# A change to a kernel

A Trainium2 kernel in Tile for eight cores. Each change is traced through the code before it is run; then its result is given, and at the end why.

## The inputs

From the reference program:

~~~python
kernel_name = 'mk_decoder_preln_d1_seqx_r4_0e44dd'
~~~

The reference program's inputs, by name, type and shape, before any split over the cores:

~~~text
x: bfloat16 [4, 512, 256]
ctx_768: bfloat16 [4, 512, 192]
L0_attn_Wq: bfloat16 [256, 256]
L0_attn_Wk: bfloat16 [256, 256]
L0_attn_Wv: bfloat16 [256, 256]
L0_attn_Wo: bfloat16 [256, 256]
L0_attn_bo: bfloat16 [256]
L0_xattn_Wq: bfloat16 [256, 256]
L0_xattn_bq: bfloat16 [256]
L0_xattn_Wkv: bfloat16 [192, 512]
L0_xattn_bkv: bfloat16 [512]
L0_xattn_Wo: bfloat16 [256, 256]
L0_xattn_bo: bfloat16 [256]
L0_ffn_gate_weight: bfloat16 [8, 256]
L0_ffn_ln_gamma: bfloat16 [256]
L0_ffn_ln_beta: bfloat16 [256]
L0_ffn_wi: bfloat16 [8, 256, 1024]
L0_ffn_wo: bfloat16 [8, 1024, 256]
L0_ffn_conf_w1: bfloat16 [128, 256]
L0_ffn_conf_b1: bfloat16 [128]
L0_ffn_conf_w2: bfloat16 [1, 128]
L0_ffn_conf_b2: bfloat16 [1]
L0_ffn_comp_w: bfloat16 [1, 256]
L0_ffn_comp_b: bfloat16 [1]
~~~

## The kernel

This version passes the check below. Parts that the changes do not touch are left out, as marked.

~~~python
import numpy as np
import ml_dtypes
import concourse.bass as bass
import concourse.tile as tile
from concourse import mybir
BF = mybir.dt.bfloat16
F32 = mybir.dt.float32
F16 = mybir.dt.float16
I32 = mybir.dt.int32
U32 = mybir.dt.uint32
ALU = mybir.AluOpType
ACTF = mybir.ActivationFunctionType
AX = mybir.AxisListType
NH = 16
EPS = 1e-5
NB = 11
ALLC = [list(range(8))]
def input_shard_spec():
    return {
        "x": (("core_a", "core_b"), None, None),
        "ctx_768": (("core_a", "core_b"), None, None),
    }
def host_tables():
# ... lines 24 to 54 left out
    e8 = np.tile(np.arange(8)[None, :], (128, 1))
    tc0 = np.concatenate(
        [np.eye(128), tri, np.ones((128, 128)), mh, 8.0 - e8, np.tile(np.arange(160)[None, :], (128, 1))], axis=1
# ... lines 58 to 65 left out
def kernel(tc, ins, outs):
# ... lines 67 to 78 left out
    ):
        cache = {}
        def t(name, shape, dt=BF):
            if name not in cache:
                cache[name] = sb.tile(shape, dt, name=name)
            return cache[name]
        def psc(shape=(128, 1024), dt=F32):
            return ps.tile(list(shape), dt, name="sc", tag="sc")
        def pm(shape, dt=F32):
            return ps.tile(shape, dt, name="m", tag="m")
        def po(shape, dt=F32):
            return ps.tile(shape, dt, name="o", tag="o")
# ... lines 91 to 142 left out
        wi = t("wi", [128, 8, 2, 1024])
# ... lines 144 to 159 left out
        V = t("V", [128, 4, NH, 17])
# ... lines 161 to 166 left out
        def swap_weights(i, cp_):
            s4 = wqkv[:, i].rearrange("p k (a two) -> p k a two", two=2)
            d4 = wsw[:, i].rearrange("p k (a two) -> p k a two", two=2)
            cp_(d4[:, :, :, 0], s4[:, :, :, 1])
            cp_(d4[:, :, :, 1], s4[:, :, :, 0])
# ... lines 172 to 192 left out
        KT = t("KT", [128, 2, 512])
# ... lines 194 to 197 left out
        def s1_stats(u):
            st = t(f"st1{u}", [128, 2, 6], F32)
            mv = t(f"mv1{u}", [128, 2, 2], F32)
            for i in range(2):
                nc.vector.bn_stats(out=st[:, i], in_=xs[:, u, i])
            for i in range(2):
                nc.vector.bn_aggr(out=mv[:, i], in_=st[:, i])
            rs = t(f"rs1{u}", [128, 2], F32)
            nc.scalar.activation(rs[:], mv[:, :, 1], ACTF.Ln, bias=epsb[:, 0:1])
            nc.scalar.activation(rs[:], rs[:], ACTF.Exp, scale=-0.5)
            return mv, rs
        def s1_norm(u, mv, rs):
            for i in range(2):
                nc.vector.tensor_scalar(
                    out=xn[:, u, i], in0=xs[:, u, i], scalar1=mv[:, i, 0:1], scalar2=rs[:, i : i + 1], op0=ALU.subtract, op1=ALU.mult
                )
        def s1_transpose(u):
            sp = po([128, 2, 128])
            for k in range(2):
                for i in range(2):
                    nc.tensor.matmul(sp[:, k], lhsT=xn[:, u, i, k * 128 : (k + 1) * 128], rhs=sel[:, i], start=(i == 0), stop=(i == 1))
            nc.scalar.copy(xq[:, u], sp[:])
            for i in range(2):
                pt = pm([128, 2, 128], BF)
                for k in range(2):
                    nc.tensor.transpose(pt[:, k], xn[:, u, i, k * 128 : (k + 1) * 128], ident)
                nc.scalar.copy(xnT[:, :, 2 * u : 2 * u + 2, i, :], pt[:].rearrange("p k (a j) -> p k a j", a=2))
        def s1_qproj(u):
            qp = po([128, 2, 2, 128])
            for ct in range(2):
                for s in range(2):
                    w = wqkv[:, 0] if s == 0 else wsw[:, 0]
                    for k in range(2):
                        nc.tensor.matmul(
                            qp[:, ct, s], lhsT=w[:, k, ct * 128 : (ct + 1) * 128], rhs=xq[:, u, k], start=(k == 0), stop=(k == 1)
                        )
            return qp
        def s1_qrope(u, qp):
            tq = wk.tile([128, 2, 2, 128], BF, name="tq")
            nc.vector.tensor_tensor(
                out=tq[:], in0=qp[:], in1=tabq[:, u, None].to_broadcast([128, 2, 2, 128]), op=ALU.mult
            )
            nc.vector.tensor_tensor(out=qr[:, u], in0=tq[:, :, 0], in1=tq[:, :, 1], op=ALU.add)
        def s1_kproj(u, ct, kp):
            for s in range(2):
                w = wqkv[:, 1] if s == 0 else wsw[:, 1]
                for k in range(2):
                    nc.tensor.matmul(
                        kp[:, s],
                        lhsT=w[:, k, ct * 128 : (ct + 1) * 128],
                        rhs=xnT[:, k, 2 * u : 2 * u + 2],
                        start=(k == 0),
                        stop=(k == 1),
                    )
        def s1_krope(u, ct, kp):
            tk = wk.tile([128, 2, 256], BF, name="tk")
            nc.vector.tensor_tensor(out=tk[:], in0=kp, in1=tabk[:, u], op=ALU.mult)
            nc.vector.tensor_tensor(out=KT[:, ct, 256 * u : 256 * u + 256], in0=tk[:, 0], in1=tk[:, 1], op=ALU.add)
        def s1_v(u):
            vp = pm([128, 2, 256])
            for j in range(2):
                for k in range(2):
                    nc.tensor.matmul(vp[:, j], lhsT=xnT[:, k, 2 * u + j], rhs=wqkv[:, 2, k], start=(k == 0), stop=(k == 1))
            nc.scalar.copy(V[:, 2 * u : 2 * u + 2, :, 0:16], vp[:].rearrange("p j (h d) -> p j h d", d=16))
        def g_kv1():
            ks = [pm([128, 2, 256])]
            s1_kproj(1, 0, ks[0])
            yield
            s1_krope(1, 0, ks[0][:])
            ks.append(pm([128, 2, 256]))
            s1_kproj(1, 1, ks[1])
            yield
            s1_krope(1, 1, ks[1][:])
            s1_v(1)
        Pb = t("Pb", [128, 4, 8, 128])
        pcount = [0]
        last_exp = [None]
        rcs = t("rcs", [128, 2, 2, NH], F32)
        def make_chunks(a, u):
            if a == 0:
                kts = [[0]] if u == 0 else [[0, 1], [2]]
                cs = [[(ct, kt, 0)] for g in kts for ct in range(2) for kt in g]
                cs.append([(0, 2 * u + 1, 64), (1, 2 * u + 1, 64)])
            else:
                cs = [[(ct, kt, 0)] for ct in range(2) for kt in range(4)]
            ph = {"a": a, "u": u, "total": sum(len(c) for c in cs) * 8, "n": 0, "O": None}
            return [(ph, c, i == len(cs) - 1) for i, c in enumerate(cs)]
        def scores(chunk):
            ph, c, _ = chunk
# ... lines 287 to 289 left out
            for ct, kt, q0 in c:
                w = 128 - q0
                K, Q = (KT, QTm) if a == 0 else (K2T, Q2m)
                hw = 512 // w
                for h0 in range(0, 8, hw):
                    hn = min(8, hw)
                    nc.tensor.matmul(
                        sc[:, n : n + hn * w],
# ... lines 298 to 302 left out
                    n += hn * w
            return sc
        def expo(chunk, sc):
            ph, c, _ = chunk
            u = ph["u"]
            if c[0][2] == 0:
                P = Pb[:, pcount[0] % 4]
                pcount[0] += 1
                last_exp[0] = nc.scalar.activation(P.rearrange("p h q -> p (h q)"), sc[:], ACTF.Exp, scale=0.25)
                return [P], (P[:, :, 0:64] if ph["a"] == 0 and c[0][1] == 2 * u else None)
            P = Ph[u]
            v = P[:].rearrange("p c h q -> p (c h) q")[:, :, 64:128]
            nc.scalar.activation(v, sc[:].rearrange("p (c q) -> p c q", q=64), ACTF.Exp, scale=0.25)
            return [P[:, 0], P[:, 1]], v
        def cut(v):
            if v is not None:
                n = v.shape[1]
                nc.vector.tensor_tensor(out=v, in0=v, in1=mdiag[:, None, :].to_broadcast([128, n, 64]), op=ALU.mult)
        def pv(chunk, Ps):
            ph, c, _ = chunk
            if ph["O"] is None:
                ph["O"] = po([128, NH, 17])
            Vt = V if ph["a"] == 0 else V2
            for (ct, kt, q0), P in zip(c, Ps):
                for h in range(8):
# ... lines 328 to 336 left out
        def attention(chunks, sides, sides2, late):
            one, two, pending = [], [], []
            done = StopIteration
            scs = [scores(chunks[0]), scores(chunks[1])]
            for i, c in enumerate(chunks):
                Ps, v = expo(c, scs[i])
                one += [f() for f in sides.get(i, [])]
                two += [f() for f in sides2.get(i, [])]
                one = [g for g in one if next(g, done) is not done]
                two = [g for g in two if next(g, done) is not done]
                if i + 2 < len(chunks):
                    scs.append(scores(chunks[i + 2]))
                cut(v)
                pending.append((c, Ps))
                keep_last = v is not None and not c[2]
                while len(pending) > (1 if keep_last else 0):
                    pv(*pending.pop(0))
                two = [g for g in two if next(g, done) is not done]
                late(i)
            for g in one + two:
                run(g)
        def run(g):
            for _ in g:
                pass
        def attn_slow(a, u, mbt):
            O = po([128, NH, 17])
            Vt = V if a == 0 else V2
            for hd in range(NH):
                ct, h = hd // 8, hd % 8
                sp = pm([128, 512])
                if a == 0:
                    nc.tensor.matmul(sp[:], lhsT=QTm[:, u, ct, h, :], rhs=KT[:, ct, :], start=True, stop=True)
                else:
                    nc.tensor.matmul(sp[:], lhsT=Q2m[:, u, ct, h, :], rhs=K2T[:, ct, :], start=True, stop=True)
                ss = wk.tile([128, 512], F32, name="ss", bufs=1)
                if a == 0:
                    nc.vector.tensor_tensor(out=ss[:], in0=sp[:], in1=mbt[:, u, :], op=ALU.add)
                else:
                    nc.vector.tensor_copy(ss[:], sp[:])
                mx = wk.tile([128, 1], F32, name="mx", bufs=1)
                nc.vector.tensor_reduce(out=mx[:], in_=ss[:], axis=AX.X, op=ALU.max)
                nc.vector.tensor_scalar(out=mx[:], in0=mx[:], scalar1=-0.25, scalar2=None, op0=ALU.mult)
                pp = xnT[:, 0].rearrange("p a b j -> p (a b j)")
                nc.scalar.activation(pp, ss[:], ACTF.Exp, scale=0.25, bias=mx[:])
                tp = pm([128, 4, 128], BF)
                for kt in range(4):
                    nc.tensor.transpose(tp[:, kt], pp[:, kt * 128 : (kt + 1) * 128], ident)
                pT = xnT[:, 1].rearrange("p a b j -> p a (b j)")
                nc.vector.tensor_copy(pT, tp[:])
                for kt in range(4):
                    nc.tensor.matmul(O[:, hd, :], lhsT=pT[:, kt], rhs=Vt[:, kt, hd, :], start=(kt == 0), stop=(kt == 3))
            return O
        def g_norm(a, u, getO, wo_i, res_in, res_out):
            if a == 1:
                nc.gpsimd.tensor_tensor(out=x2b[:, u], in0=x2[:, u], in1=bo2[:], op=ALU.add)
            O = getO()
            rc = rcs[:, a, u]
            nc.vector.reciprocal(rc, O[:, :, 16])
            cxh = wk.tile([128, NH, 16], BF, name="cxh")
# ... lines 396 to 398 left out
            yield
            pt = pm([128, 2, 128], BF)
            cf2 = cxh[:].rearrange("p h d -> p (h d)")
            for k in range(2):
                nc.tensor.transpose(pt[:, k], cf2[:, k * 128 : (k + 1) * 128], ident)
            cT = wk.tile([128, 2, 128], BF, name="cT")
            nc.vector.tensor_copy(cT[:], pt[:])
            yield
            yp = pm([128, 256])
            for k in range(2):
                nc.tensor.matmul(yp[:], lhsT=cT[:, k], rhs=w3[:, wo_i, k], start=(k == 0), stop=(k == 1))
            nc.vector.tensor_tensor(out=res_out, in0=yp[:], in1=res_in, op=ALU.add)
        x2 = t("x2", [128, 2, 256], F32)
        x2b = t("x2b", [128, 2, 256], F32)
        x3 = t("x3", [128, 2, 256], F32)
        xb = t("xb", [128, 2, 256], F32)
        colT = t("colT", [128, 26], F32)
        bo2 = t("bo2", [128, 256], F32)
        def g_q2(u):
# ... lines 418 to 423 left out
            yield
            nc.scalar.activation(rs[:], mv[:, 1:2], ACTF.Ln, bias=epsb[:, 0:1])
            nc.scalar.activation(rs[:], rs[:], ACTF.Exp, scale=-0.5)
            yield
            xn2 = wk.tile([128, 256], BF, name="xn2")
# ... lines 429 to 431 left out
            yield
            pt = pm([128, 2, 128], BF)
            for k in range(2):
                nc.tensor.transpose(pt[:, k], xn2[:, k * 128 : (k + 1) * 128], ident)
            xT = wk.tile([128, 2, 128], BF, name="xT")
            nc.vector.tensor_copy(xT[:], pt[:])
            yield
            qp = pm([128, 2, 128])
            for ct in range(2):
                for k in range(2):
# ... lines 442 to 444 left out
            q2 = wk.tile([128, 2, 128], BF, name="q2")
            for ct in range(2):
                nc.vector.tensor_scalar(
                    out=q2[:, ct], in0=qp[:, ct], scalar1=colT[:, 4 + ct : 5 + ct], scalar2=None, op0=ALU.add
                )
            mask8("g", Q2m[:, u, 1], q2[:, 1])
# ... lines 451 to 453 left out
        def g_norm34(u):
# ... lines 455 to 461 left out
            yield
            nc.scalar.activation(rs[:, 0:1], mv[:, 1:2], ACTF.Ln, scale=1.0 + EPS, bias=epsb[:, 1:2])
            nc.scalar.activation(rs[:, 2:3], mv[:, 1:2], ACTF.Ln, bias=epsb[:, 0:1])
            nc.scalar.activation(rs[:, 1:2], rs[:, 0:1], ACTF.Exp, scale=-0.5)
            nc.scalar.activation(rs[:, 3:4], rs[:, 2:3], ACTF.Exp, scale=-0.5)
            yield
            nc.vector.tensor_scalar(
                out=z[:, u], in0=x3[:, u], scalar1=mv[:, 0:1], scalar2=rs[:, 1:2], op0=ALU.subtract, op1=ALU.mult
            )
            yield
            pt = pm([128, 2, 128], BF)
            for k in range(2):
                nc.tensor.transpose(pt[:, k], z[:, u, k * 128 : (k + 1) * 128], ident)
            zT = wk.tile([128, 2, 128], BF, name="zT")
            nc.vector.tensor_copy(zT[:], pt[:])
            yield
            lp = pm([128, 8])
            for k in range(2):
                nc.tensor.matmul(lp[:], lhsT=zT[:, k], rhs=gwg[:, k], start=(k == 0), stop=(k == 1))
            l = t(f"l{u}", [128, 8], F32)
            nc.vector.tensor_tensor(out=l[:], in0=lp[:], in1=gateb[:], op=ALU.add)
            gating(u, l)
        def g_norm34_dve(u):
# ... lines 485 to 492 left out
            xc = wk.tile([128, 256], BF, name="xc", bufs=1)
            nc.vector.tensor_scalar(out=va[:, 0:1], in0=mv[:, 1:2], scalar1=1.0 + EPS, scalar2=EPS * EPS, op0=ALU.mult, op1=ALU.add)
            nc.vector.tensor_scalar(out=va[:, 1:2], in0=mv[:, 1:2], scalar1=EPS, scalar2=None, op0=ALU.add)
            nc.vector.tensor_scalar(out=xc[:], in0=x3[:, u], scalar1=mv[:, 0:1], scalar2=None, op0=ALU.subtract)
            nc.vector.tensor_scalar(
                out=y[:].bitcast(I32), in0=va[:].bitcast(I32), scalar1=-0.5, scalar2=1597463007.0, op0=ALU.mult, op1=ALU.add
            )
            def step():
                nc.vector.tensor_tensor(out=a[:], in0=va[:], in1=y[:], op=ALU.mult)
                nc.vector.scalar_tensor_tensor(out=a[:], in0=a[:], scalar=-0.5, in1=y[:], op0=ALU.mult, op1=ALU.mult)
                nc.vector.scalar_tensor_tensor(out=y[:], in0=a[:], scalar=1.5, in1=y[:], op0=ALU.add, op1=ALU.mult)
            step()
            yield
            pt = pm([128, 2, 128], BF)
            for k in range(2):
                nc.tensor.transpose(pt[:, k], xc[:, k * 128 : (k + 1) * 128], ident)
            zT = wk.tile([128, 2, 128], BF, name="zT")
            nc.vector.tensor_copy(zT[:], pt[:])
            step()
            step()
            yield
            lp = pm([128, 8])
            for k in range(2):
                nc.tensor.matmul(lp[:], lhsT=zT[:, k], rhs=gwg[:, k], start=(k == 0), stop=(k == 1))
            l = t(f"l{u}", [128, 8], F32)
            nc.vector.scalar_tensor_tensor(out=l[:], in0=lp[:], scalar=y[:, 0:1], in1=gateb[:], op0=ALU.mult, op1=ALU.add)
            gating(u, l)
            nc.vector.tensor_scalar(
                out=z[:, u], in0=x3[:, u], scalar1=mv[:, 0:1], scalar2=y[:, 0:1], op0=ALU.subtract, op1=ALU.mult
            )
        def residual(u):
            mv, r3 = fr[u][0:2]
            xr = wk.tile([128, 256], F32, name="xr", bufs=1)
            nc.vector.tensor_scalar(
                out=xr[:], in0=x3[:, u], scalar1=mv[:, 0:1], scalar2=r3, op0=ALU.subtract, op1=ALU.mult
            )
            nc.gpsimd.tensor_tensor(out=resid[:, u], in0=x3[:, u], in1=xr[:], op=ALU.add)
        gwg = t("gwg", [128, 2, 8])
        gwb = t("gwb", [128, 2, 8])
# ... lines 532 to 536 left out
        def gating(u, lp):
            oh = ohc[:, 8 * u : 8 * u + 8]
            m = t(f"gm{u}", [128, 2], F32)
            nc.vector.tensor_reduce(out=m[:, 0:1], in_=lp[:], axis=AX.X, op=ALU.max)
            v = t(f"gv{u}", [128, 8], F32)
            nc.vector.scalar_tensor_tensor(out=v[:], in0=lp[:], scalar=m[:, 0:1], in1=w8, op0=ALU.is_equal, op1=ALU.mult)
            mv = t(f"gmv{u}", [128, 1], F32)
            nc.vector.tensor_reduce(out=mv[:], in_=v[:], axis=AX.X, op=ALU.max)
            nc.vector.tensor_scalar(out=oh, in0=v[:], scalar1=mv[:, 0:1], scalar2=None, op0=ALU.is_equal)
            lgs[u] = (lp, m)
        lgs = {}
        def weight(u):
            lp, m = lgs[u]
            lg = t(f"lg{u}", [128, 8], F32)
            nc.vector.tensor_scalar(out=lg[:], in0=lp[:], scalar1=m[:, 0:1], scalar2=None, op0=ALU.subtract)
            th = t(f"th{u}", [128, 2, 8], F32)
            nc.scalar.activation(th[:, 0], lg[:], ACTF.Tanh, scale=0.5)
            nc.gpsimd.tensor_scalar(out=th[:, 1], in0=th[:, 0], scalar1=-1.0, scalar2=1.0, op0=ALU.mult, op1=ALU.add)
            nc.vector.reciprocal(th[:, 1], th[:, 1])
            sm = t(f"sm{u}", [128, 1], F32)
            nc.vector.scalar_tensor_tensor(
                out=th[:, 0], in0=th[:, 0], scalar=1.0, in1=th[:, 1], op0=ALU.add, op1=ALU.mult, accum_out=sm[:]
            )
            nc.vector.reciprocal(wgt[:, u : u + 1], sm[:])
        def route(u):
            oh = ohc[:, 8 * u : 8 * u + 8]
            rk = pm([128, 2, 8])
            nc.tensor.matmul(rk[:, 0], lhsT=tri, rhs=oh, start=True, stop=True)
            nc.tensor.matmul(rk[:, 1], lhsT=ones, rhs=oh, start=True, stop=True)
            P = t(f"Pm{u}", [128, 384])
            r = t(f"rt{u}", [128, 4], F32)
            sc8 = t(f"sc8{u}", [128, 8], F32)
            nc.vector.scalar_tensor_tensor(
                out=sc8[:], in0=rk[:, 0], scalar=1.0, in1=oh, op0=ALU.mult, op1=ALU.mult, accum_out=r[:, 0:1]
            )
            nc.vector.scalar_tensor_tensor(
                out=P[:, 0:256].rearrange("p (e j) -> p e j", e=8),
                in0=iota32[:, None, :].to_broadcast([128, 8, 32]),
                scalar=r[:, 0:1],
                in1=oh[:, :, None].to_broadcast([128, 8, 32]),
                op0=ALU.is_equal,
                op1=ALU.mult,
            )
            return [rk, r, P]
        def gather(u, P, s0, s1, XT):
            gp = po([128, 2, s1 - s0])
            for k in range(2):
                nc.tensor.matmul(gp[:, k], lhsT=z[:, u, k * 128 : (k + 1) * 128], rhs=P[:, s0:s1], start=True, stop=True)
            n = s1 - s0
            for a0 in range(0, n, 128):
                a1 = min(n, a0 + 128)
                for k in range(2):
                    nc.vector.tensor_scalar(
                        out=XT[:, k, s0 + a0 : s0 + a1],
                        in0=gp[:, k, a0:a1],
                        scalar1=colT[:, k : k + 1],
                        scalar2=colT[:, 2 + k : 3 + k],
                        op0=ALU.mult,
                        op1=ALU.add,
                    )
        zer = t("zer", [128, 8], F32)
        nc.gpsimd.memset(zer[:], 0.0)
        def g_extras(u, rk, r, P):
            oh = ohc[:, 8 * u : 8 * u + 8]
            xe = t(f"xe{u}", [128, 4, 8], F32)
            nE = xe[:, 3]
            nc.vector.tensor_copy(nE, rk[:, 1])
            nc.vector.tensor_scalar(out=r[:, 2:3], in0=r[:, 0:1], scalar1=31.5, scalar2=-1000.0, op0=ALU.is_lt, op1=ALU.mult)
            nc.vector.tensor_scalar(out=xe[:, 0], in0=nE, scalar1=32.5, scalar2=None, op0=ALU.is_gt)
            yield
            nc.vector.scalar_tensor_tensor(out=xe[:, 0], in0=nE, scalar=64.5, in1=xe[:, 0], op0=ALU.is_gt, op1=ALU.add)
            nc.vector.scalar_tensor_tensor(out=xe[:, 0], in0=nE, scalar=96.5, in1=xe[:, 0], op0=ALU.is_gt, op1=ALU.add)
            nc.vector.tensor_tensor_scan(out=xe[:, 1], data0=xe[:, 0], data1=zer[:], initial=0.0, op0=ALU.add, op1=ALU.add)
            yield
            xid = t(f"xid{u}", [128, 4], F32)
            tmp8 = t(f"tmp8{u}", [128, 3, 8], F32)
            for k in range(3):
                nc.vector.tensor_scalar(
                    out=tmp8[:, k], in0=xe[:, 1], scalar1=float(k) + 0.5, scalar2=None, op0=ALU.is_lt, op1=ALU.add, accum_out=xid[:, k : k + 1]
                )
            xidi = t(f"xidi{u}", [128, 3], I32)
            nc.vector.tensor_tensor(out=xe[:, 2], in0=xe[:, 1], in1=xe[:, 0], op=ALU.subtract)
            nc.vector.tensor_scalar(out=xidi[:], in0=xid[:, 0:3], scalar1=7.0, scalar2=None, op0=ALU.min)
            yield
            sc8 = t(f"sc8{u}", [128, 8], F32)
            nc.vector.scalar_tensor_tensor(
                out=sc8[:], in0=xe[:, 2], scalar=32.0, in1=oh, op0=ALU.mult, op1=ALU.mult, accum_out=r[:, 1:2]
            )
            nc.vector.tensor_scalar(
                out=r[:, 3:4], in0=r[:, 0:1], scalar1=r[:, 1:2], scalar2=r[:, 2:3], op0=ALU.add, op1=ALU.add
            )
            nc.vector.tensor_scalar(out=P[:, 256:384], in0=iotaX, scalar1=r[:, 3:4], scalar2=None, op0=ALU.is_equal)
        def flat(ap, pat):
            return ap.rearrange(pat)
        alias = {
            (0, 0): flat(Q2m[:, 0], "p a h q -> p (a h q)"),
            (0, 1): flat(Q2m[:, 1], "p a h q -> p (a h q)"),
            (0, 2): (flat(xs[:], "p a b d -> p (a b d)"), flat(cx[:], "p a d -> p (a d)")),
            (1, 0): (flat(wkv[:], "p k d -> p (k d)"), flat(wsw[:], "p a k d -> p (a k d)")),
            (1, 1): flat(Ph[0][:], "p c h q -> p (c h q)"),
            (1, 2): flat(Ph[1][:], "p c h q -> p (c h q)"),
        }
        def spare(u, which, k):
            if u == 0:
                w = wix[:, k] if which == 0 else wox[:, k].rearrange("p (h i) d -> p h (i d)", h=2)
                return [w[:, 0], w[:, 1]]
            w = alias[(which, k)]
            return list(w) if isinstance(w, tuple) else [w[:, 0:1024], w[:, 1024:2048]]
        def spare_weights(u):
            xidi = t(f"xidi{u}", [128, 3], I32)
            for k in range(3):
                s = spare(u, 0, k)
                if u == 0:
                    ev = nc.values_load(xidi[0:1, k : k + 1], engines=(mybir.EngineType.SP,), min_val=0, max_val=7)
                    nc.sync.dma_start(out=wix[:, k], in_=wi[:, bass.ds(ev, 1)].rearrange("p o k i -> p (o k) i"))
                else:
                    ev = nc.values_load(xidi[0:1, k : k + 1], engines=(mybir.EngineType.DVE,), min_val=0, max_val=7)
                    for h in range(2):
                        nc.vector.tensor_copy(s[h], wi[:, bass.ds(ev, 1), h].rearrange("p o i -> p (o i)"))
            for k in range(3):
                s = spare(u, 1, k)
                ev = nc.values_load(xidi[0:1, k : k + 1], engines=(mybir.EngineType.Pool,), min_val=0, max_val=7)
                for h in range(2):
                    nc.gpsimd.tensor_copy(s[h], wo[:, bass.ds(ev, 1), 4 * h : 4 * h + 4].rearrange("p o i d -> p (o i d)"))
        def w_up(u, b, k, i):
            if b < 8:
                return wi[:, b, k, i * 128 : (i + 1) * 128]
            return spare(u, 0, b - 8)[k][:, i * 128 : (i + 1) * 128]
        def w_down(u, b, i):
            if b < 8:
                return wo[:, b, i]
            return spare(u, 1, b - 8)[i // 4][:, (i % 4) * 256 : (i % 4 + 1) * 256]
        def combine_matrix(u):
            P = fr[u][4]
            pt = pm([128, 3, 128], BF)
            for g in range(3):
                nc.tensor.transpose(pt[:, g], P[:, g * 128 : (g + 1) * 128], ident)
            PT = t(f"PT{u}", [128, 3, 128])
            nc.vector.tensor_copy(PT[:], pt[:])
        hTs = [t(f"hT{u}", [128, NB, 8, 32]) for u in range(2)]
        XTs = [t(f"XT{u}", [128, 2, 352]) for u in range(2)]
        def blocks_of(g):
            return list(range(4 * g, min(NB, 4 * g + 4)))
        def g_up(u, g, hold):
            hp = psc([128, 4, 8, 32])
            hold[(u, g)] = hp
            for j, b in enumerate(blocks_of(g)):
                for i in range(8):
                    for k in range(2):
                        nc.tensor.matmul(
                            hp[:, j, i],
                            lhsT=w_up(u, b, k, i),
                            rhs=XTs[u][:, k, b * 32 : (b + 1) * 32],
                            start=(k == 0),
                            stop=(k == 1),
                        )
                    yield
        def gelu(u, g, hold):
            nb = len(blocks_of(g))
            nc.scalar.activation(
                hTs[u][:, 4 * g : 4 * g + nb].rearrange("p b i s -> p (b i s)"),
                hold[(u, g)][:, 0:nb].rearrange("p b i s -> p (b i s)"),
                ACTF.Gelu,
            )
        def down(u, g):
            nb = len(blocks_of(g))
            yp = pm([128, 256])
            for i in range(8):
                for j, b in enumerate(blocks_of(g)):
                    nc.tensor.matmul(
                        yp[32 * j : 32 * j + 32, :],
                        lhsT=hTs[u][:, b, i],
                        rhs=w_down(u, b, i),
                        start=(i == 0),
                        stop=(i == 7),
                        tile_position=(0, 32 * j),
                    )
            nc.vector.tensor_copy(Ys[u][0 : 32 * nb, g], yp[0 : 32 * nb])
        Ys = [t(f"Y{u}", [128, 3, 256]) for u in range(2)]
        for u in range(2):
            nc.gpsimd.memset(Ys[u][96:128, 2], 0.0)
        def g_front(u):
            yield from (g_norm34(u) if u == 0 else g_norm34_dve(u))
            yield
            fr[u] += route(u)
            yield
            gather(u, fr[u][4], 0, 256, XTs[u])
        def ohcount():
            rflat = rcs[:].rearrange("p a u h -> p (a u h)")
            lt = t("lt", [128, 64], F32)
            nc.vector.tensor_scalar(out=lt[:], in0=rflat, scalar1=1e25, scalar2=None, op0=ALU.is_lt)
            sf = t("sf", [128, 64], F32)
            cnt = t("cnt", [128, 1], F32)
            nc.vector.scalar_tensor_tensor(
                out=sf[:], in0=rflat, scalar=1e-30, in1=lt[:], op0=ALU.is_gt, op1=ALU.mult, accum_out=cnt[:]
            )
            nc.vector.tensor_copy(ohc[:, 16:17], cnt[:])
# ... lines 734 to 737 left out
        ov = out[:, :, :].rearrange("b (u j two) d -> u j b two d", u=2, two=2)
        def exchange_onehots():
            with tc.collective(replica_groups=ALLC, shared_outs=[ohall[:]], sems=1) as cc:
                (recv,) = cc.sems
                cc.remote_dma_broadcast_einops(ohall[:], ohc[:], remote_sem=recv, repeat="R p f -> S p R f")
                cc.wait_inc(recv, 16, acquire=[ohall[:]])
        def capacity():
            om = t("om", [128, 2, 8, 16])
            os_ = t("os", [128, 2, 16])
            for a in range(2):
                nc.vector.tensor_tensor(
                    out=om[:, a], in0=ohall[:, :, 0:16], in1=cf[:, 8 * a : 8 * a + 8, None].to_broadcast([128, 8, 16]), op=ALU.mult
                )
                with nc.allow_low_precision("sums of at most eight one-hots are exact"):
                    nc.vector.tensor_reduce(out=os_[:, a], in_=om[:, a].rearrange("p r f -> p f r"), axis=AX.X, op=ALU.add)
            rg = pm([128, 2, 8])
            for u in range(2):
                seq = [(tri, ohc[:, 8 * u : 8 * u + 8]), (trip, os_[:, 1, 8 * u : 8 * u + 8])]
                seq += [(ones, os_[:, 0, 0:8]), (ones, os_[:, 0, 8:16])]
                if u == 1:
                    seq += [(ones, ohc[:, 0:8]), (ones, os_[:, 1, 0:8])]
                for i, (l, r) in enumerate(seq):
                    nc.tensor.matmul(rg[:, u], lhsT=l, rhs=r, start=(i == 0), stop=(i == len(seq) - 1))
            for u in range(2):
                kk = wk.tile([128, 8], F32, name="kk")
                nc.vector.tensor_scalar(out=kk[:], in0=rg[:, u], scalar1=511.5, scalar2=None, op0=ALU.is_lt)
                nc.vector.scalar_tensor_tensor(
                    out=kk[:], in0=kk[:], scalar=1.0, in1=ohc[:, 8 * u : 8 * u + 8], op0=ALU.mult, op1=ALU.mult, accum_out=keep[:, u : u + 1]
                )
        def finish(u):
            PT, Y = cache[f"PT{u}"], Ys[u]
            nc.vector.tensor_tensor(out=keep[:, u : u + 1], in0=keep[:, u : u + 1], in1=wgt[:, u : u + 1], op=ALU.mult)
            cp = po([128, 256])
            for g in range(3):
                nc.tensor.matmul(cp[:], lhsT=PT[:, g], rhs=Y[:, g], start=(g == 0), stop=(g == 2))
            nc.vector.scalar_tensor_tensor(
                out=fin[:, u], in0=cp[:], scalar=keep[:, u : u + 1], in1=resid[:, u], op0=ALU.mult, op1=ALU.add
            )
        def output(u):
            with tc.collective(replica_groups=ALLC, shared_outs=[every[u]], sems=1) as cc:
                (recv,) = cc.sems
                cc.remote_dma_broadcast_einops(every[u], fin[:, u], remote_sem=recv, repeat="R p f -> S p R f")
                cc.wait_inc(recv, 16, acquire=[every[u]])
            ev_ = every[u].rearrange("p (b two) d -> p b two d", two=2)
            if u == 0:
                nc.sync.dma_start(out=ov[u], in_=ev_)
            else:
                nc.sync.dma_start(out=ov[u, :, 0:2], in_=ev_[:, 0:2])
                nc.scalar.dma_start(out=ov[u, :, 2:4], in_=ev_[:, 2:4])
        hold = {}
        def moe_tail(between, fill):
            for n in between:
                for _ in range(n):
                    next(fill, None)
            exchange_onehots()
            gelu(0, 0, hold)
            down(0, 0)
            run(fill)
            gelu(0, 1, hold)
            gather(0, fr[0][4], 256, 352, XTs[0])
            down(0, 1)
            ext = g_extras(1, *fr[1][2:5])
            run(g_up(1, 0, hold))
            gelu(1, 0, hold)
            run(ext)
            run(g_up(0, 2, hold))
            gelu(0, 2, hold)
            gather(1, fr[1][4], 256, 352, XTs[1])
            combine_matrix(0)
            capacity()
            weight(0)
            residual(0)
            spare_weights(1)
            run(g_up(1, 1, hold))
            gelu(1, 1, hold)
            down(0, 2)
            finish(0)
            output(0)
            weight(1)
            residual(1)
            down(1, 0)
            run(g_up(1, 2, hold))
            gelu(1, 2, hold)
            combine_matrix(1)
            down(1, 1)
            down(1, 2)
            finish(1)
            output(1)
        def g_ckv():
            ptc = pm([128, 26], BF)
            nc.tensor.transpose(ptc[:], rows[:], ident[0:26, 0:26])
            nc.vector.tensor_copy(colT[:], ptc[:])
            gate_setup()
            yield
            cxT = xs[:].rearrange("p a b (c d) -> p a (b c) d", d=128)
            for kt in range(4):
                if kt == 2:
                    yield
                pt = pm([128, 2, 128], BF)
                for k in range(2):
                    nc.tensor.transpose(pt[:, k], cx[:, kt, k * 128 : (k + 1) * 128], ident)
                nc.scalar.copy(cxT[:, :, kt], pt[:])
            for ct in range(2):
                yield
                kp = pm([128, 512])
                for k in range(2):
                    nc.tensor.matmul(kp[:], lhsT=wkv[:, k, ct * 128 : (ct + 1) * 128], rhs=cxT[:, k], start=(k == 0), stop=(k == 1))
                nc.scalar.activation(K2T[:, ct], kp[:], ACTF.Identity, bias=colT[:, 6 + ct : 7 + ct])
            for kt2 in range(2):
                yield
                vp = pm([128, 2, 256])
                for j in range(2):
                    for k in range(2):
                        nc.tensor.matmul(vp[:, j], lhsT=cxT[:, k, 2 * kt2 + j], rhs=wkv[:, k, 256:512], start=(k == 0), stop=(k == 1))
                nc.scalar.copy(V2[:, 2 * kt2 : 2 * kt2 + 2, :, 0:16], vp[:].rearrange("p j (h d) -> p j h d", d=16))
            yield
            nc.gpsimd.memset(V2[:, :, :, 16:17], 1.0)
            bvb = t("bvb", [128, 2, 128])
            for k in range(2):
                nc.gpsimd.tensor_copy(bvb[:, k], colT[:, 24 + k : 25 + k].to_broadcast([128, 128]))
            bp = pm([128, 256])
            for k in range(2):
                nc.tensor.matmul(bp[:], lhsT=bvb[:, k], rhs=w3[:, 2, k], start=(k == 0), stop=(k == 1))
            nc.vector.tensor_tensor(out=bo2[:], in0=bp[:], in1=bob[:, 1], op=ALU.add)
            gate_bias()
        def gate_setup():
            for k in range(2):
                nc.gpsimd.tensor_scalar(
                    out=gwg[:, k], in0=colT[:, 8 + 8 * k : 16 + 8 * k], scalar1=colT[:, k : k + 1], scalar2=1.0, op0=ALU.mult, op1=ALU.mult
                )
                nc.gpsimd.tensor_copy(gwb[:, k], colT[:, 8 + 8 * k : 16 + 8 * k])
                nc.gpsimd.tensor_copy(bbc[:, k], colT[:, 2 + k : 3 + k].to_broadcast([128, 128]))
        def gate_bias():
            gp = pm([128, 8])
            for k in range(2):
                nc.tensor.matmul(gp[:], lhsT=bbc[:, k], rhs=gwb[:, k], start=(k == 0), stop=(k == 1))
            nc.vector.tensor_copy(gateb[:], gp[:])
        E = mybir.EngineType
        if True:
# ... lines 877 to 898 left out
            mask8("g", QTm[:, 1, 1], qr[:, 1, 1])
            mask8("v", QTm[:, 1, 0], qr[:, 1, 0])
            for u in range(2):
                nc.gpsimd.tensor_tensor(out=xb[:, u], in0=xo[:, u], in1=bob[:, 0], op=ALU.add)
            phases = [make_chunks(a, u) for a in range(2) for u in range(2)]
            OP = [p[0][0] for p in phases]
            def g_chain(u):
                yield from g_norm(0, u, lambda: OP[u]["O"], 0, xb[:, u], x2[:, u])
                yield from g_q2(u)
            def g_chain3(u):
                yield from g_norm(1, u, lambda: OP[2 + u]["O"], 2, x2b[:, u], x3[:, u])
                yield from g_front(u)
                if u == 0:
                    yield from g_extras(0, *fr[0][2:5])
                    spare_weights(0)
            def g_fill():
                yield from g_up(0, 0, hold)
                yield from g_up(0, 1, hold)
            fill = g_fill()
            def late(i):
                if i == 24:
                    for _ in range(12):
                        next(fill)
            attention(
                sum(phases, []),
                {0: [g_kv1], 1: [g_ckv]},
                {3: [lambda: g_chain(0)], 10: [lambda: g_chain(1)], 18: [lambda: g_chain3(0)]},
                late,
            )
            def between():
                with tc.issue_after(last_exp[0].ins):
                    nc.scalar.preload_act_table_set("gelu_and_others")
                gaps = iter([10, 8, 20, 6, 30, 8, 8])
                for n, _ in enumerate(g_chain3(1)):
                    if n == 1:
                        ohcount()
                    yield next(gaps, 8)
            moe_tail(between(), fill)
        tc.no_sync_barrier()
        pc = pm([128, 8])
        nc.tensor.matmul(pc[:], lhsT=ones, rhs=ohall[:, :, 16], start=True, stop=True)
        tot = t("tot", [1, 1], F32)
        nc.vector.tensor_reduce(out=tot[:], in_=pc[0:1, :], axis=AX.X, op=ALU.add)
        flag = t("flag", [1, 1], I32)
        nc.vector.tensor_copy(flag[:], tot[:])
        rv = nc.values_load(flag[0:1, 0:1], min_val=0, max_val=65536)
        with tc.If(rv < 65536):
            mbt = cx[:].rearrange("p a b -> p (a b)").rearrange("p (a b) -> p a b", a=2)
            nc.sync.dma_start(out=mbt, in_=mb_d[bass.ds(hh, 1)].rearrange("o p u w -> (o p) u w"))
            for u in range(2):
                run(g_norm(0, u, lambda: attn_slow(0, u, mbt), 0, xb[:, u], x2[:, u]))
                run(g_q2(u))
            for u in range(2):
                run(g_norm(1, u, lambda: attn_slow(1, u, None), 2, x2b[:, u], x3[:, u]))
                run(g_front(u))
                if u == 0:
                    run(g_extras(0, *fr[0][2:5]))
                    spare_weights(0)
            ohcount()
            def both():
                yield from g_up(0, 0, hold)
                yield from g_up(0, 1, hold)
            moe_tail([0], both())
~~~

## The check

Each version is built for the chip and then run in the instruction-level simulator with its race detector on. The run must end, and the outputs must be finite and agree with the reference within bounds. A version can fail by a data race, a semaphore race, a deadlock, NaN or inf, wrong values, a read of memory that it has not written, or a refusal by the build. The simulator fills memory that was never written with NaN and refuses most reads of bytes that still belong to an earlier tile. Tile gives a tile its slot at its first write; tiles of one tag take their slots in the order in which the code first writes them, while other ready work may be reordered; a deadlock over slots is found when the kernel is built. The race detector takes semaphore waits and drains, with what follows from them, as order. Queue order serves between TensorE's matmuls and transposes, except in the row-tile case below; on another engine it does not order a compute instruction's write after an earlier compute instruction's read, whatever the distance. It also counts as data races, when nothing orders them, two engines on one PSUM bank and 32-partition quadrant, reads included; two matmuls from different row tiles of one tiling mode into one bank and quadrant; and two Pool instructions in which different Q7 cores both read or both write the same 16 partitions, the cores being counted from each operand's start partition. A wait on an engine's compute instruction covers its earlier compute instructions. Most reads of SBUF or PSUM bytes last written under another tensor's name are refused, padding included.

## Change 1, to the kernel above

~~~diff
--- before.py
+++ after.py
@@ -509,7 +509,6 @@
             zT = wk.tile([128, 2, 128], BF, name="zT")
             nc.vector.tensor_copy(zT[:], pt[:])
             step()
-            step()
             yield
             lp = pm([128, 8])
             for k in range(2):
@@ -577,30 +576,22 @@
                 op0=ALU.is_equal,
                 op1=ALU.mult,
             )
+            nc.vector.tensor_copy(t(f"xe{u}", [128, 4, 8], F32)[:, 3], rk[:, 1])
             return [rk, r, P]
         def gather(u, P, s0, s1, XT):
             gp = po([128, 2, s1 - s0])
             for k in range(2):
                 nc.tensor.matmul(gp[:, k], lhsT=z[:, u, k * 128 : (k + 1) * 128], rhs=P[:, s0:s1], start=True, stop=True)
-            n = s1 - s0
-            for a0 in range(0, n, 128):
-                a1 = min(n, a0 + 128)
-                for k in range(2):
-                    nc.vector.tensor_scalar(
-                        out=XT[:, k, s0 + a0 : s0 + a1],
-                        in0=gp[:, k, a0:a1],
-                        scalar1=colT[:, k : k + 1],
-                        scalar2=colT[:, 2 + k : 3 + k],
-                        op0=ALU.mult,
-                        op1=ALU.add,
-                    )
+            nc.vector.tensor_scalar(
+                out=XT[:, 0, s0:s1], in0=gp[:, 0], scalar1=colT[:, 0:1], scalar2=colT[:, 2:3], op0=ALU.mult, op1=ALU.add
+            )
+            nc.scalar.activation(XT[:, 1, s0:s1], gp[:, 1], ACTF.Identity, scale=colT[:, 1:2], bias=colT[:, 3:4])
         zer = t("zer", [128, 8], F32)
         nc.gpsimd.memset(zer[:], 0.0)
         def g_extras(u, rk, r, P):
             oh = ohc[:, 8 * u : 8 * u + 8]
             xe = t(f"xe{u}", [128, 4, 8], F32)
             nE = xe[:, 3]
-            nc.vector.tensor_copy(nE, rk[:, 1])
             nc.vector.tensor_scalar(out=r[:, 2:3], in0=r[:, 0:1], scalar1=31.5, scalar2=-1000.0, op0=ALU.is_lt, op1=ALU.mult)
             nc.vector.tensor_scalar(out=xe[:, 0], in0=nE, scalar1=32.5, scalar2=None, op0=ALU.is_gt)
             yield
@@ -646,13 +637,12 @@
             xidi = t(f"xidi{u}", [128, 3], I32)
             for k in range(3):
                 s = spare(u, 0, k)
+                ev = nc.values_load(xidi[0:1, k : k + 1], engines=(mybir.EngineType.SP,), min_val=0, max_val=7)
                 if u == 0:
-                    ev = nc.values_load(xidi[0:1, k : k + 1], engines=(mybir.EngineType.SP,), min_val=0, max_val=7)
                     nc.sync.dma_start(out=wix[:, k], in_=wi[:, bass.ds(ev, 1)].rearrange("p o k i -> p (o k) i"))
                 else:
-                    ev = nc.values_load(xidi[0:1, k : k + 1], engines=(mybir.EngineType.DVE,), min_val=0, max_val=7)
                     for h in range(2):
-                        nc.vector.tensor_copy(s[h], wi[:, bass.ds(ev, 1), h].rearrange("p o i -> p (o i)"))
+                        nc.sync.dma_start(out=s[h], in_=wi[:, bass.ds(ev, 1), h].rearrange("p o i -> p (o i)"))
             for k in range(3):
                 s = spare(u, 1, k)
                 ev = nc.values_load(xidi[0:1, k : k + 1], engines=(mybir.EngineType.Pool,), min_val=0, max_val=7)
@@ -668,11 +658,11 @@
             return spare(u, 1, b - 8)[i // 4][:, (i % 4) * 256 : (i % 4 + 1) * 256]
         def combine_matrix(u):
             P = fr[u][4]
-            pt = pm([128, 3, 128], BF)
+            pt = po([128, 3, 128], BF)
             for g in range(3):
                 nc.tensor.transpose(pt[:, g], P[:, g * 128 : (g + 1) * 128], ident)
             PT = t(f"PT{u}", [128, 3, 128])
-            nc.vector.tensor_copy(PT[:], pt[:])
+            nc.scalar.copy(PT[:], pt[:])
         hTs = [t(f"hT{u}", [128, NB, 8, 32]) for u in range(2)]
         XTs = [t(f"XT{u}", [128, 2, 352]) for u in range(2)]
         def blocks_of(g):
@@ -690,7 +680,7 @@
                             start=(k == 0),
                             stop=(k == 1),
                         )
-                    yield
+                    yield 54
         def gelu(u, g, hold):
             nb = len(blocks_of(g))
             nc.scalar.activation(
@@ -698,9 +688,9 @@
                 hold[(u, g)][:, 0:nb].rearrange("p b i s -> p (b i s)"),
                 ACTF.Gelu,
             )
-        def down(u, g):
+        def g_down(u, g):
             nb = len(blocks_of(g))
-            yp = pm([128, 256])
+            yp = po([128, 256])
             for i in range(8):
                 for j, b in enumerate(blocks_of(g)):
                     nc.tensor.matmul(
@@ -711,7 +701,11 @@
                         stop=(i == 7),
                         tile_position=(0, 32 * j),
                     )
-            nc.vector.tensor_copy(Ys[u][0 : 32 * nb, g], yp[0 : 32 * nb])
+                yield 130
+            if (u, g) == (1, 2):
+                nc.vector.tensor_copy(Ys[u][0 : 32 * nb, g], yp[0 : 32 * nb])
+            else:
+                nc.scalar.copy(Ys[u][0 : 32 * nb, g], yp[0 : 32 * nb])
         Ys = [t(f"Y{u}", [128, 3, 256]) for u in range(2)]
         for u in range(2):
             nc.gpsimd.memset(Ys[u][96:128, 2], 0.0)
@@ -785,42 +779,51 @@
                 nc.sync.dma_start(out=ov[u, :, 0:2], in_=ev_[:, 0:2])
                 nc.scalar.dma_start(out=ov[u, :, 2:4], in_=ev_[:, 2:4])
         hold = {}
-        def moe_tail(between, fill):
-            for n in between:
-                for _ in range(n):
-                    next(fill, None)
-            exchange_onehots()
+        def g_first():
+            yield from g_up(0, 0, hold)
             gelu(0, 0, hold)
-            down(0, 0)
-            run(fill)
+            yield from g_up(0, 1, hold)
             gelu(0, 1, hold)
+            yield from g_down(0, 0)
+            combine_matrix(0)
+            yield 200
             gather(0, fr[0][4], 256, 352, XTs[0])
-            down(0, 1)
+            yield 100
+            yield from g_down(0, 1)
+        def take(g, ns):
+            while ns > 0:
+                n = next(g, None)
+                if n is None:
+                    return
+                ns -= n
+        def moe_tail(chain, gaps, fill):
+            for i, _ in enumerate(chain):
+                take(fill, gaps[i])
+            weight(0)
+            residual(0)
+            take(fill, 1e9)
             ext = g_extras(1, *fr[1][2:5])
+            run(g_up(0, 2, hold))
+            gelu(0, 2, hold)
             run(g_up(1, 0, hold))
             gelu(1, 0, hold)
             run(ext)
-            run(g_up(0, 2, hold))
-            gelu(0, 2, hold)
+            spare_weights(1)
             gather(1, fr[1][4], 256, 352, XTs[1])
-            combine_matrix(0)
             capacity()
-            weight(0)
-            residual(0)
-            spare_weights(1)
             run(g_up(1, 1, hold))
             gelu(1, 1, hold)
-            down(0, 2)
+            run(g_down(0, 2))
             finish(0)
             output(0)
             weight(1)
             residual(1)
-            down(1, 0)
+            combine_matrix(1)
+            run(g_down(1, 0))
             run(g_up(1, 2, hold))
             gelu(1, 2, hold)
-            combine_matrix(1)
-            down(1, 1)
-            down(1, 2)
+            run(g_down(1, 1))
+            run(g_down(1, 2))
             finish(1)
             output(1)
         def g_ckv():
@@ -911,10 +914,7 @@
                 if u == 0:
                     yield from g_extras(0, *fr[0][2:5])
                     spare_weights(0)
-            def g_fill():
-                yield from g_up(0, 0, hold)
-                yield from g_up(0, 1, hold)
-            fill = g_fill()
+            fill = g_first()
             def late(i):
                 if i == 24:
                     for _ in range(12):
@@ -925,15 +925,16 @@
                 {3: [lambda: g_chain(0)], 10: [lambda: g_chain(1)], 18: [lambda: g_chain3(0)]},
                 late,
             )
-            def between():
-                with tc.issue_after(last_exp[0].ins):
-                    nc.scalar.preload_act_table_set("gelu_and_others")
-                gaps = iter([10, 8, 20, 6, 30, 8, 8])
+            with tc.issue_after(last_exp[0].ins):
+                nc.scalar.preload_act_table_set("gelu_and_others")
+            def second():
                 for n, _ in enumerate(g_chain3(1)):
                     if n == 1:
                         ohcount()
-                    yield next(gaps, 8)
-            moe_tail(between(), fill)
+                    yield
+                    if n == 3:
+                        exchange_onehots()
+            moe_tail(second(), [500, 400, 1800, 700, 1300, 700, 700, 700], fill)
         tc.no_sync_barrier()
         pc = pm([128, 8])
         nc.tensor.matmul(pc[:], lhsT=ones, rhs=ohall[:, :, 16], start=True, stop=True)
@@ -955,7 +956,5 @@
                     run(g_extras(0, *fr[0][2:5]))
                     spare_weights(0)
             ohcount()
-            def both():
-                yield from g_up(0, 0, hold)
-                yield from g_up(0, 1, hold)
-            moe_tail([0], both())
+            exchange_onehots()
+            moe_tail([], [], g_first())
~~~

### Trace

1. The diff, in order:
 - `g_norm34_dve`: one `step()` removed (DVE tiles `a`, `y`).
 - `route`: copy of `rk[:, 1]` into `xe[:, 3]` moved here from `g_extras`.
 - `gather`: four or two DVE ops become one DVE op for k=0 and one ACT Identity for k=1, on a tag "o" tile.
 - `spare_weights(1)`: DVE copies become SP DMAs with SP register loads.
 - `combine_matrix`: tag "m" to "o", copy on ACT.
 - `g_up`: yields 54. `down` becomes generator `g_down`, tag "o", yields 130, copy on ACT except (1, 2).
 - `moe_tail`: reordered; `g_first` and `take` are new; `exchange_onehots()` leaves it.
 - `late`'s fill is `g_first()`; the preload moves out of the generator `between()`; `second()` calls `exchange_onehots()` at `n == 3`.
 - Slow path: `exchange_onehots()` after `ohcount()`, then `moe_tail([], [], g_first())`.

2. The `step()` count. Old: three steps in all; new: two. Starting from a bit-trick estimate with about 3.4e-2 relative error, one Newton step gives about 1.8e-3 and the second about 5e-6. The scale feeds both `l` and `z`. A positive scale error near 5e-6 could flip only an almost tied argmax. Small enough for no verdict.

3. `xe` in `route`. `t(f"xe{u}", ...)` caches by name, so `g_extras` receives the same tile, and `nE = xe[:, 3]` is written in `route` before `g_extras(u)` starts. `rk` comes back in `fr[u]` but is no longer read there, so its "m" slot frees sooner. Source PSUM, engine DVE, output SBUF: legal.

4. `gather`. `gp` for 0..256 is 2*256*4 = 2048 bytes, exactly one bank; for 256..352 it is 768 bytes. DVE reads `gp[:, 0]` and ACT reads `gp[:, 1]`: one bank, two engines. Could they collide? Both name the same tile, and Tile's bank tracking orders any same-bank pair of two engines within a tensor, so a wait stands between them. ACT takes [128, 1] pointer scale and bias, so `colT[:, 1:2]` and `colT[:, 3:4]` are legal; its func(scale*in+bias) equals mult then add.

5. `spare_weights(1)` by DMA. `s[h]` is [128, 1024] and the source `wi[:, ev, h]` is [128, 1024]; both are SBUF with the partition in dim 0. The targets for u=1 are the `Q2m` halves, and `xs` and `cx`. Their last readers (scores, `cxT` readers, transposes of `cx`) precede in code, and Tile adds the waits. `g_up(1, 2)` reads them much later. `xidi1` is finished because `run(ext)` precedes. No hole.

6. "o" slots. `g_down(0, 0)` may hold a tile across yields while `gather(1)` asks for its own. Can that cycle? The remaining matmuls of `g_down(0, 0)` need only `hT0` and `wo`, nothing from `gather(1)`; they can issue ahead of the waiting write. `combine_matrix(0)` needs `P` and `ident`, both done. The pool's buffer count is on left-out lines, but with no dependency from the earlier tile on the later one no cycle appears. `g_down` writes 32-partition column tiles, not row tiles; sizes 1024 and 768 bytes fit a bank.

7. Generators by hand. `g_up` yields inside the `i` loop, so (0, 0) gives 32. `late(24)` takes 12; gap 500 takes 10, 400 takes 8, leaving 2. Gap 1800 takes those 2, then `gelu(0, 0)`, then 32 of (0, 1). `gelu(0, 1)` and six trips of `g_down(0, 0)` fill 700. `combine_matrix(0)` comes after `attention` returned, which runs `g_chain3(0)` to the end, so P columns 256:384 exist. `take(fill, 1e9)` ends on `None`. `gaps` has 8 entries against six printed yields. No index trouble on the printed lines.

8. The moved `exchange_onehots()`. It sends `ohc[:]`, all of it, by `remote_dma_broadcast_einops(ohall[:], ohc[:], ...)`. Writers of `ohc`: `gating(u)` writes `ohc[:, 8*u : 8*u+8]`, and `ohcount()` writes column 16. Previously the call followed the complete chain. Is `ohc[:, 8:16]` written by `n == 3`? Yields of `g_chain3(1)`:
 - n=0: `g_norm` after `cxh`.
 - n=1: after `cT`; `ohcount()` writes column 16.
 - n=2: `g_norm34_dve` after its first `step()`.
 - n=3: after the `zT` copy and second `step()`.
 - n=4: `g_front`'s yield, after `lp`, `l` and `gating(1, l)`.
 - n=5: after `route`.

9. In `second()` the body for n=3 is `yield`, then `exchange_onehots()`, and only then is the next item pulled from `g_chain3(1)`. That next pull is what runs `gating(1, l)`. So the broadcast is traced before `oh = ohc[:, 8:16]` is written. Hidden lines of `g_norm` or `g_norm34_dve` could add yields, but any extra yield would put n=3 still earlier. Tile derives dependencies from traced order, so the later `gating(1)` write becomes a write after the read; it is not waited for.

10. What the read finds. Columns 0:8 come from `gating(0)`, column 16 from `ohcount`; 8:16 have no printed writer ahead of the broadcast. An initial memset, if any, would have to sit on left-out lines; none is printed, and the passing order needed none. The simulator holds NaN there, so the DMA reads never-written bytes on every core. Downstream, `capacity` multiplies `ohall[:, :, 0:16]`, and `keep` and `finish` would follow.

11. The slow path calls the exchange after both `g_front` runs, so it is sound, but it runs only after the fast path. `weight(0)` uses `lgs[0]` and `residual(0)` uses `fr[0]`, both set; those moves close.

12. Ranking. The shared bank in `gather` closes by Tile's same-tensor tracking, and the "o" tag shows no cycle. The early broadcast is certain on every schedule, since it is fixed by trace order. The forecast is a read of unwritten `ohc[:, 8:16]`. Only a hidden initialisation of `ohc` would change that, and then counts for the second half would be missing instead.

Verdict before the run: it reads memory that it has not written, or goes out of bounds (chance of passing: 8 in 100).

### Result

The version read memory that it had not written, or went out of bounds.

~~~text
concourse.bass_interp.WorkerFailure: Worker process crashed during simulation: 5 (exit code 1), 7 (exit code 1)
Worker 5 raised RuntimeError: Attempt to read data for sbuf tensor ohc_219 (id: 51) accessed memory that's partially uninitialized
(The other workers' errors are in this exception's `raised`, and on stderr.)
~~~

## Trying a fix

Steps 8 to 10 found it: `ohc_219` is the `ohc` of `exchange_onehots()`, and the partly unwritten bytes fit `ohc[:, 8:16]`. The set-off line is `if n == 3:`. The repair needs a send after `gating(1, l)`; testing `lgs` is safe whatever yields the left-out lines hold.

~~~diff
--- before.py
+++ after.py
@@ -929,10 +929,12 @@
                 nc.scalar.preload_act_table_set("gelu_and_others")
             def second():
+                sent = False
                 for n, _ in enumerate(g_chain3(1)):
                     if n == 1:
                         ohcount()
                     yield
-                    if n == 3:
+                    if 1 in lgs and not sent:
                         exchange_onehots()
+                        sent = True
             moe_tail(second(), [500, 400, 1800, 700, 1300, 700, 700, 700], fill)
         tc.no_sync_barrier()
~~~

`gating(1, l)` sets `lgs[1]` after writing its eight columns, so the one send follows both gatings and `ohcount()`, with `route(1)` and `gather(1)` still behind it. The yield count and `gaps` stay as they were, and the slow path is untouched. The remaining risk is a fault that the crash hid, in the reordered tail, the SP copies of spare weights or the ACT half of `gather`; none is visible, so a pass is likely. Chance of passing: 80 in 100.

The patched version passed the check.

The run confirms that a send gated on `lgs` reads no unwritten byte of `ohc`, and that the rest of the change passes the check; the patched version was not run on a chip. The patch cures the fault. On the printed yields the broadcast is traced one item of `g_chain3(1)` later, which gives up part of its early place. A call after the loop would also be ordered, but later still.

## Why change 1 failed

The deciding rule, no read of memory that the program has not written, comes from the check and the message. Before the change `moe_tail` called the exchange only after the whole chain, so both `gating` calls were traced ahead of the read. Tile takes dependencies from traced order and does not make a read wait for a later write. On a chip the early send would carry whatever the unwritten columns held, and `capacity()` would count it; whether an output changes was not run.

The trace in hindsight. The forecast was right, through the real cause. Steps 8 and 9 decided it: the yield list, and the pull that runs `gating(1, l)` after the exchange. Step 9 allowed for hidden yields, and step 10 for a hidden initialisation of `ohc`; the result rules out a full initialisation. Step 6 noted that the buffer count is left out and argued from the dependencies instead. The pass of the patched version shows no slot deadlock in the other changes as built and no bank race on the path that ran, and settles nothing about the chip.

To carry over. When a call that reads a whole tile is moved into a generator-driven loop, list which yield each partial writer precedes, and check that every slice the call reads has its intended write traced before the call.
